# A change to a kernel

A Trainium2 kernel in Tile for eight cores. Each change is traced through the code before it is run; then its result is given, and at the end why.

## The inputs

From the reference program:

~~~python
kernel_name = 'mk_adj_preln_d1_adj_r2_369c6d'
~~~

The reference program's inputs, by name, type and shape, before any split over the cores:

~~~text
x: bfloat16 [64, 128, 128]
adj: bfloat16 [64, 128, 128]
L0_gnn_w_se: bfloat16 [3, 128]
L0_gnn_b_se: bfloat16 [3]
L0_gnn_conv1_w: bfloat16 [128, 128, 1]
L0_gnn_bn1_g: bfloat16 [128]
L0_gnn_bn1_b: bfloat16 [128]
L0_gnn_bn1_m: bfloat16 [128]
L0_gnn_bn1_v: bfloat16 [128]
L0_gnn_conv2_w: bfloat16 [128, 128, 17]
L0_gnn_bn2_g: bfloat16 [128]
L0_gnn_bn2_b: bfloat16 [128]
L0_gnn_bn2_m: bfloat16 [128]
L0_gnn_bn2_v: bfloat16 [128]
L0_gnn_w_msg: bfloat16 [128, 128]
L0_gnn_b_msg: bfloat16 [128]
L0_gnn_w_ih: bfloat16 [384, 256]
L0_gnn_b_ih: bfloat16 [384]
L0_gnn_w_hh: bfloat16 [384, 128]
L0_gnn_b_hh: bfloat16 [384]
~~~

## The kernel

This version passes the check below.

~~~python
import concourse.bass as bass
from concourse import mybir
from concourse.libnrt import PhysicalAddress, logical_to_physical_core_id, fabric_of
from concourse.masks import make_identity
BF = mybir.dt.bfloat16
F32 = mybir.dt.float32
ALU = mybir.AluOpType
ACT = mybir.ActivationFunctionType
EPS = 1e-5
def input_shard_spec():
    s = (("core_a", "core_b", "hbm"), None, None)
    return {"x": s, "adj": s}
def _phys_of(logical):
    for k in range(128):
        pa = PhysicalAddress.from_phys(k)
        if pa.to_logical() == logical:
            return pa
    raise AssertionError(logical)
def kernel(tc, ins, outs):
    nc = tc.nc
    P = "L0_gnn_"
    x, adj, out = ins["x"], ins["adj"], outs[0]
    w = {k[len(P):]: v for k, v in ins.items() if k.startswith(P)}
    from contextlib import ExitStack
    with ExitStack() as st:
        cp = st.enter_context(tc.sbuf_pool(name="cp", bufs=1))
        wk = st.enter_context(tc.sbuf_pool(name="wk", bufs=2))
        tp = st.enter_context(tc.psum_pool(name="tp", bufs=2))
        mm = st.enter_context(tc.psum_pool(name="mm", bufs=2))
        gp = st.enter_context(tc.psum_pool(name="gp", bufs=1))
        x_sb = [cp.tile([128, 4, 128], BF, name=f"x{c}") for c in range(2)]
        xp_sb = [cp.tile([128, 4, 128], BF, name=f"xp{c}") for c in range(2)]
        adj_sb = [cp.tile([128, 4, 128], BF, name=f"adj{c}") for c in range(2)]
        pr1 = cp.tile([16, 128], BF, name="pr1")
        pr2 = cp.tile([16, 128], BF, name="pr2")
        w1 = cp.tile([128, 128], BF, name="w1")
        w2 = cp.tile([128, 128 * 17], BF, name="w2")
        wmsg = cp.tile([128, 128], BF, name="wmsg")
        wse = cp.tile([4, 128], BF, name="wse")
        wih = cp.tile([128, 3, 256], BF, name="wih")
        whh = cp.tile([128, 3, 128], BF, name="whh")
        bmsg = cp.tile([1, 128], BF, name="bmsg")
        bse = cp.tile([128, 3], BF, name="bse")
        for c in range(2):
            nc.sync.dma_start(out=x_sb[c][:], in_=x[4 * c:4 * c + 4].rearrange("b n d -> n b d"))
        nc.scalar.dma_start(out=w1[:], in_=w["conv1_w"].rearrange("o i k -> o (i k)"))
        nc.scalar.dma_start(out=w2[:], in_=w["conv2_w"].rearrange("o i k -> o (i k)"))
        for i, n in enumerate(["bn2_g", "bn2_b", "bn2_m", "bn2_v"]):
            nc.sync.dma_start(out=pr1[4 + i:5 + i, :], in_=w[n][None, :])
        for i, n in enumerate(["bn1_g", "bn1_b", "bn1_m", "bn1_v"]):
            nc.gpsimd.dma_start(out=pr1[i:i + 1, :], in_=w[n][None, :])
        nc.sync.dma_start(out=wmsg[:], in_=w["w_msg"][:, :])
        for c in range(2):
            nc.sync.dma_start(out=adj_sb[c][:], in_=adj[4 * c:4 * c + 4].rearrange("b n m -> n b m"))
        ident = cp.tile([128, 128], BF, name="ident")
        make_identity(nc, ident[:])
        nc.gpsimd.memset(wse[:], 0.0)
        nc.gpsimd.dma_start(out=wse[0:3, :], in_=w["w_se"][:, :])
        nc.gpsimd.dma_start(out=bse[:], in_=w["b_se"][None, :].partition_broadcast(128) if False else w["b_se"][None, :].broadcast_to([128, 3]))
        nc.gpsimd.dma_start(out=bmsg[:], in_=w["b_msg"][None, :])
        nc.sync.dma_start(out=wih[:], in_=w["w_ih"].rearrange("(g o) i -> o g i", g=3))
        nc.sync.dma_start(out=whh[:], in_=w["w_hh"].rearrange("(g o) i -> o g i", g=3))
        nc.gpsimd.dma_start(out=pr2[0:3, :], in_=w["b_ih"].rearrange("(g o) -> g o", g=3))
        nc.gpsimd.dma_start(out=pr2[3:6, :], in_=w["b_hh"].rearrange("(g o) -> g o", g=3))
        for c in range(2):
            nc.sync.dma_start(
                out=xp_sb[c][:],
                in_=x[4 * c:4 * c + 4].rearrange("b n d -> (b n) d").rearrange("(p j) d -> p j d", j=4))
        h1p = cp.tile([128, 8, 144], BF, name="h1p")
        nc.gpsimd.memset(h1p[:, :, 0:8], 0.0)
        nc.gpsimd.memset(h1p[:, :, 136:144], 0.0)
        ones = cp.tile([1, 128], BF, name="ones")
        nc.gpsimd.memset(ones[:], 1.0)
        L = [cp.tile([128, 4, 8], BF, name=f"L{c}") for c in range(2)]
        R = [cp.tile([128, 4, 4, 8], BF, name=f"R{c}") for c in range(2)]
        for c in range(2):
            nc.gpsimd.memset(L[c][:], 0.0)
            nc.gpsimd.memset(L[c][:, :, 5:7], 1.0)
            nc.gpsimd.memset(R[c][:], 0.0)
            for j in range(4):
                nc.gpsimd.memset(R[c][:, j, j, 3:5], 1.0)
        xn = [cp.tile([128, 4, 128], BF, name=f"xn{c}") for c in range(2)]
        for c in range(2):
            st6 = wk.tile([128, 4, 6], F32, name="st6")
            mv = wk.tile([128, 4, 2], F32, name="mv")
            rs = wk.tile([128, 4], F32, name="rs")
            nm = wk.tile([128, 4], F32, name="nm")
            for b in range(4):
                nc.vector.bn_stats(st6[:, b, :], x_sb[c][:, b, :])
            for b in range(4):
                nc.vector.bn_aggr(mv[:, b, :], st6[:, b, :])
            nc.scalar.activation(rs[:], mv[:, :, 1], ACT.Ln, bias=EPS)
            nc.scalar.activation(rs[:], rs[:], ACT.Exp, scale=-0.5)
            nc.vector.scalar_tensor_tensor(nm[:], mv[:, :, 0], -1.0, rs[:], ALU.mult, ALU.mult)
            for b in range(4):
                if b % 2 == 0:
                    nc.vector.tensor_scalar(xn[c][:, b, :], x_sb[c][:, b, :], rs[:, b:b + 1], nm[:, b:b + 1], ALU.mult, ALU.add)
                else:
                    nc.scalar.activation(xn[c][:, b, :], x_sb[c][:, b, :], ACT.Relu, bias=nm[:, b:b + 1], scale=rs[:, b:b + 1])
        wmT = cp.tile([128, 132], BF, name="wmT")
        w1T = cp.tile([128, 128], BF, name="w1T")
        ps = tp.tile([128, 1024], BF, name="tps")
        nc.tensor.transpose(ps[:, 0:128], w1[:], ident[:])
        nc.tensor.transpose(ps[:, 128:256], wmsg[:], ident[:])
        nc.tensor.transpose(ps[:, 256:260], wse[:], ident[0:4, 0:4])
        nc.scalar.copy(w1T[:], ps[:, 0:128])
        nc.scalar.copy(wmT[:], ps[:, 128:260])
        prm1 = cp.tile([128, 8], F32, name="prm1")
        ps = tp.tile([128, 1024], BF, name="tps")
        nc.tensor.transpose(ps[:, 0:8], pr1[0:8, :], ident[0:8, 0:8])
        nc.vector.tensor_copy(prm1[:], ps[:, 0:8])
        sc = cp.tile([128, 4], F32, name="sc")
        v2 = prm1[:].rearrange("p (a k) -> p k a", k=4)
        nc.scalar.activation(sc[:, 0:2], v2[:, 3, :], ACT.Ln, bias=EPS)
        nc.scalar.activation(sc[:, 0:2], sc[:, 0:2], ACT.Exp, scale=-0.5)
        nc.vector.tensor_tensor(sc[:, 0:2], sc[:, 0:2], v2[:, 0, :], ALU.mult)
        nc.vector.tensor_tensor(sc[:, 2:4], sc[:, 0:2], v2[:, 2, :], ALU.mult)
        nc.vector.tensor_tensor(sc[:, 2:4], v2[:, 1, :], sc[:, 2:4], ALU.subtract)
        w2s = cp.tile([128, 128 * 17], BF, name="w2s")
        nc.vector.tensor_scalar(w2s[:], w2[:], sc[:, 1:2], None, ALU.mult)
        w2v = w2s[:].rearrange("p (i k) -> p k i", k=17)
        w2T = cp.tile([128, 17, 128], BF, name="w2T")
        hT = [cp.tile([128, 512], BF, name=f"hT{c}") for c in range(2)]
        def do_hT(c):
            ps = tp.tile([128, 1024], BF, name="tps")
            for b in range(4):
                nc.tensor.transpose(ps[:, b * 128:(b + 1) * 128], xn[c][:, b, :], ident[:])
            nc.vector.tensor_scalar(hT[c][:], ps[:, 0:512], 0.0, None, ALU.max)
        def do_conv1(c):
            pm = mm.tile([128, 512], F32, name="pm")
            nc.tensor.matmul(pm[:], w1T[:], hT[c][:], start=True, stop=True)
            nc.scalar.activation(
                h1p[:, 4 * c:4 * c + 4, 8:136], pm[:].rearrange("p (b n) -> p b n", b=4), ACT.Relu,
                bias=sc[:, 2:3], scale=sc[:, 0:1])
        def do_w2T(lo, hi):
            ps = tp.tile([128, 1024], BF, name="tps")
            for k in range(lo, hi):
                nc.tensor.transpose(ps[:, (k - lo) * 128:(k - lo + 1) * 128], w2v[:, k, :], ident[:])
            nc.scalar.copy(w2T[:, lo:hi, :].rearrange("p k o -> p (k o)"), ps[:, 0:(hi - lo) * 128])
        do_hT(0)
        do_hT(1)
        do_w2T(0, 8)
        do_conv1(0)
        do_w2T(8, 16)
        do_conv1(1)
        do_w2T(16, 17)
        xcT = [cp.tile([128, 512], BF, name=f"xcT{c}") for c in range(2)]
        def do_conv2(c):
            pm = mm.tile([128, 512], F32, name="pm")
            for k in range(17):
                nc.tensor.matmul(pm[:], w2T[:, k, :], h1p[:, 4 * c:4 * c + 4, k:k + 128], start=(k == 0), stop=False)
            nc.tensor.matmul(pm[:], ident[:], hT[c][:], start=False, stop=True)
            nc.scalar.activation(xcT[c][:], pm[:], ACT.Relu, bias=sc[:, 3:4], scale=1.0)
        msg = [cp.tile([128, 4, 128], BF, name=f"msg{c}") for c in range(2)]
        am = [cp.tile([128, 512], BF, name=f"am{c}") for c in range(2)]
        xnT = [cp.tile([128, 512], BF, name=f"xnT{c}") for c in range(2)]
        def do_msg(c):
            pm = mm.tile([128, 512], F32, name="pm")
            psx = mm.tile([128, 512], F32, name="psx", bufs=1) if False else None
            pv = pm[:].rearrange("p (b d) -> p b d", b=4)
            for b in range(4):
                nc.tensor.matmul(pv[:, b, :], ones[:], bmsg[:], start=(b == 0), stop=False)
            for b in range(4):
                nc.tensor.matmul(pv[:, b, :], hT[c][:, b * 128:(b + 1) * 128], wmT[:, 0:128], start=False, stop=(b == 3))
            nc.vector.tensor_scalar(msg[c][:], pv, 0.0, None, ALU.max)
            p2 = mm.tile([128, 512], F32, name="pm")
            for b in range(4):
                nc.tensor.matmul(p2[:, b * 4:b * 4 + 4], hT[c][:, b * 128:(b + 1) * 128], wmT[:, 128:132], start=(b == 0), stop=(b == 3))
            s = wk.tile([128, 4, 3], BF, name="s")
            sq3 = wk.tile([128, 4, 3], F32, name="sq3")
            sq = wk.tile([128, 4, 1], F32, name="sq")
            nc.vector.tensor_tensor(s[:], p2[:, 0:16].rearrange("p (b k) -> p b k", b=4)[:, :, 0:3],
                                    bse[:, None, :].broadcast_to([128, 4, 3]), ALU.add)
            nc.vector.tensor_tensor(sq3[:], s[:], s[:], ALU.mult)
            nc.vector.tensor_reduce(sq[:], sq3[:], mybir.AxisListType.X, ALU.add)
            Rd = R[c][:].rearrange("p i j k -> p (i j) k")[:, 0:16:5, :]
            nc.vector.tensor_scalar(L[c][:, :, 0:3], s[:], 2.0, None, ALU.mult)
            nc.vector.tensor_copy(Rd[:, :, 0:3], s[:])
            nc.vector.tensor_scalar(L[c][:, :, 3:4], sq[:], -1.0, None, ALU.mult)
            nc.vector.scalar_tensor_tensor(L[c][:, :, 4:5], sq[:], -1.0, L[c][:, :, 3:4], ALU.mult, ALU.subtract)
            nc.vector.tensor_copy(Rd[:, :, 5:7], L[c][:, :, 3:5])
            ps = tp.tile([128, 1024], BF, name="tps")
            nc.tensor.transpose(ps[0:32, 0:128], L[c][:].rearrange("p b k -> p (b k)"), ident[:])
            for j in range(4):
                nc.tensor.transpose(ps[0:32, 128 + j * 128:256 + j * 128], R[c][:, j, :, :].rearrange("p b k -> p (b k)"), ident[:])
            lr = wk.tile([32, 640], BF, name="lr")
            nc.vector.tensor_copy(lr[:], ps[0:32, 0:640])
            pd = mm.tile([128, 512], F32, name="pm")
            nc.tensor.matmul(pd[:], lr[:, 0:128], lr[:, 128:640], start=True, stop=True)
            ex = wk.tile([128, 512], BF, name="ex")
            nc.scalar.activation(ex[:], pd[:], ACT.Exp)
            pa = tp.tile([128, 1024], BF, name="tps")
            for b in range(4):
                nc.tensor.transpose(pa[:, b * 128:(b + 1) * 128], adj_sb[c][:, b, :], ident[:])
            nc.vector.tensor_tensor(am[c][:], ex[:], pa[:, 0:512], ALU.mult)
        def do_nmp(c):
            pm = mm.tile([128, 512], F32, name="pm")
            for b in range(4):
                nc.tensor.matmul(pm[:, b * 128:(b + 1) * 128], msg[c][:, b, :], am[c][:, b * 128:(b + 1) * 128], start=(b == 0), stop=(b == 3))
            nc.vector.tensor_copy(xnT[c][:], pm[:])
        do_msg(0)
        do_conv2(0)
        do_msg(1)
        do_nmp(0)
        do_conv2(1)
        do_nmp(1)
        gw = cp.tile([128, 9, 128], BF, name="gw")
        ps = tp.tile([128, 1024], BF, name="tps")
        for g in range(3):
            for hh in range(2):
                i = g * 2 + hh
                nc.tensor.transpose(ps[:, i * 128:(i + 1) * 128], wih[:, g, hh * 128:(hh + 1) * 128], ident[:])
        for g in range(2):
            nc.tensor.transpose(ps[:, (6 + g) * 128:(7 + g) * 128], whh[:, g, :], ident[:])
        nc.vector.tensor_copy(gw[:, 0:8, :].rearrange("p k o -> p (k o)"), ps[:])
        ps = tp.tile([128, 1024], BF, name="tps")
        nc.tensor.transpose(ps[:, 0:128], whh[:, 2, :], ident[:])
        nc.tensor.transpose(ps[:, 128:134], pr2[0:6, :], ident[0:6, 0:6])
        nc.vector.tensor_copy(gw[:, 8, :], ps[:, 0:128])
        gb6 = cp.tile([128, 6], F32, name="gb6")
        gb = cp.tile([128, 2], F32, name="gb")
        nc.vector.tensor_copy(gb6[:], ps[:, 128:134])
        nc.vector.tensor_tensor(gb[:], gb6[:, 0:2], gb6[:, 3:5], ALU.add)
        o_sb = [cp.tile([128, 512], BF, name=f"o{c}") for c in range(2)]
        def do_gru(c):
            pr = gp.tile([128, 512], F32, name="pr")
            pz = gp.tile([128, 512], F32, name="pz")
            pi = gp.tile([128, 512], F32, name="pi")
            ph = gp.tile([128, 512], F32, name="ph")
            nc.tensor.matmul(ph[:], gw[:, 8, :], hT[c][:], start=True, stop=True)
            nc.tensor.matmul(pr[:], gw[:, 6, :], hT[c][:], start=True, stop=False)
            nc.tensor.matmul(pr[:], gw[:, 1, :], xnT[c][:], start=False, stop=False)
            nc.tensor.matmul(pz[:], gw[:, 7, :], hT[c][:], start=True, stop=False)
            nc.tensor.matmul(pz[:], gw[:, 3, :], xnT[c][:], start=False, stop=False)
            nc.tensor.matmul(pi[:], gw[:, 5, :], xnT[c][:], start=True, stop=False)
            nc.tensor.matmul(pr[:], gw[:, 0, :], xcT[c][:], start=False, stop=True)
            nc.tensor.matmul(pi[:], gw[:, 4, :], xcT[c][:], start=False, stop=True)
            nc.tensor.matmul(pz[:], gw[:, 2, :], xcT[c][:], start=False, stop=True)
            r = wk.tile([128, 512], BF, name="r")
            z = wk.tile([128, 512], BF, name="z")
            t = wk.tile([128, 512], BF, name="t")
            u = wk.tile([128, 512], BF, name="u")
            n = wk.tile([128, 512], BF, name="n")
            d = wk.tile([128, 512], BF, name="d")
            nc.scalar.activation(r[:], pr[:], ACT.Sigmoid, bias=gb[:, 0:1])
            nc.vector.scalar_tensor_tensor(t[:], ph[:], gb6[:, 5:6], r[:], ALU.add, ALU.mult)
            nc.vector.tensor_tensor(u[:], pi[:], t[:], ALU.add)
            nc.scalar.activation(z[:], pz[:], ACT.Sigmoid, bias=gb[:, 1:2])
            nc.scalar.activation(n[:], u[:], ACT.Tanh, bias=gb6[:, 2:3])
            nc.vector.tensor_tensor(d[:], hT[c][:], n[:], ALU.subtract)
            nc.vector.tensor_tensor(d[:], d[:], z[:], ALU.mult)
            nc.vector.tensor_tensor(n[:], d[:], n[:], ALU.add)
            po = mm.tile([128, 512], F32, name="pm")
            nv = n[:].rearrange("p (q j) -> p j q", j=4)
            for j in range(4):
                nc.tensor.matmul(po[:, j * 128:(j + 1) * 128], nv[:, j, :], ident[:], start=(j == 0), stop=(j == 3))
            nc.vector.tensor_tensor(o_sb[c][:], po[:], xp_sb[c][:].rearrange("p j d -> p (j d)"), ALU.add)
        do_gru(0)
        do_gru(1)
        land = cp.tile([128, 2, 8, 512], BF, name="land")
        ov = out.rearrange("(r c b) n d -> c r (b n d)", r=8, c=2)
        fab = fabric_of("TRN2")
        with tc.collective(replica_groups=[list(range(8))], shared_outs=[land[:]], sems=2) as cc:
            for arm in tc.SwitchCoreId([mybir.EngineType.Pool, mybir.EngineType.SP], n=128):
                base = arm.logical - arm.logical % 8
                rank = arm.logical % 8
                tgt = _phys_of(base)
                def mask_from(pa):
                    return fab.reachable_engines(pa.rid, int(pa.se_id), tgt.rid, int(tgt.se_id))
                if rank:
                    for c in range(2):
                        cc.remote_dma(land[:, c, rank, :], o_sb[c][:], remote_sem=cc.sems[c],
                                      pid=tgt.pnc, routing_id=tgt.rid, dma_engine_mask=mask_from(arm.pa))
                else:
                    cc.wait_entry_barrier(synchronizes=[land[:]])
                    inc = sum(bin(mask_from(_phys_of(base + r))).count("1") for r in range(1, 8))
                    for c in range(2):
                        nc.sync.dma_start(out=ov[c, 0].rearrange("(p f) -> p f", p=128), in_=o_sb[c][:])
                        cc.wait_inc(cc.sems[c], inc, acquire=[land[:]])
                        nc.sync.dma_start(out=ov[c, 1:8].rearrange("r (p f) -> p r f", p=128), in_=land[:, c, 1:8, :])
~~~

## The check

Each version is built for the chip and then run in the instruction-level simulator with its race detector on. The run must end, and the outputs must be finite and agree with the reference within bounds. A version can fail by a data race, a semaphore race, a deadlock, NaN or inf, wrong values, a read of memory that it has not written, or a refusal by the build. The simulator fills memory that was never written with NaN and refuses most reads of bytes that still belong to an earlier tile. Tile gives a tile its slot at its first write; tiles of one tag take their slots in the order in which the code first writes them, while other ready work may be reordered; a deadlock over slots is found when the kernel is built.

## Change 1, to the kernel above

~~~diff
--- before.py
+++ after.py
@@ -1,12 +1,13 @@
-import concourse.bass as bass
+from contextlib import ExitStack
 from concourse import mybir
-from concourse.libnrt import PhysicalAddress, logical_to_physical_core_id, fabric_of
+from concourse.libnrt import PhysicalAddress, fabric_of
 from concourse.masks import make_identity
 BF = mybir.dt.bfloat16
 F32 = mybir.dt.float32
 ALU = mybir.AluOpType
 ACT = mybir.ActivationFunctionType
 EPS = 1e-5
+GROUPS = [(0, 512), (512, 256), (768, 256)]
 def input_shard_spec():
     s = (("core_a", "core_b", "hbm"), None, None)
     return {"x": s, "adj": s}
@@ -21,18 +22,19 @@
     P = "L0_gnn_"
     x, adj, out = ins["x"], ins["adj"], outs[0]
     w = {k[len(P):]: v for k, v in ins.items() if k.startswith(P)}
-    from contextlib import ExitStack
     with ExitStack() as st:
         cp = st.enter_context(tc.sbuf_pool(name="cp", bufs=1))
         wk = st.enter_context(tc.sbuf_pool(name="wk", bufs=2))
         tp = st.enter_context(tc.psum_pool(name="tp", bufs=2))
         mm = st.enter_context(tc.psum_pool(name="mm", bufs=2))
         gp = st.enter_context(tc.psum_pool(name="gp", bufs=1))
-        x_sb = [cp.tile([128, 4, 128], BF, name=f"x{c}") for c in range(2)]
-        xp_sb = [cp.tile([128, 4, 128], BF, name=f"xp{c}") for c in range(2)]
+        land = cp.tile([128, 4, 8, 256], BF, name="land")
+        cc = st.enter_context(
+            tc.collective(replica_groups=[list(range(8))], shared_outs=[land[:]], sems=len(GROUPS)))
+        x_sb = [cp.tile([128, 2, 2, 128], BF, name=f"x{c}") for c in range(2)]
         adj_sb = [cp.tile([128, 4, 128], BF, name=f"adj{c}") for c in range(2)]
-        pr1 = cp.tile([16, 128], BF, name="pr1")
-        pr2 = cp.tile([16, 128], BF, name="pr2")
+        pr1 = cp.tile([8, 128], BF, name="pr1")
+        pr2 = cp.tile([6, 128], BF, name="pr2")
         w1 = cp.tile([128, 128], BF, name="w1")
         w2 = cp.tile([128, 128 * 17], BF, name="w2")
         wmsg = cp.tile([128, 128], BF, name="wmsg")
@@ -41,31 +43,38 @@
         whh = cp.tile([128, 3, 128], BF, name="whh")
         bmsg = cp.tile([1, 128], BF, name="bmsg")
         bse = cp.tile([128, 3], BF, name="bse")
-        for c in range(2):
-            nc.sync.dma_start(out=x_sb[c][:], in_=x[4 * c:4 * c + 4].rearrange("b n d -> n b d"))
+        ident = cp.tile([128, 128], BF, name="ident")
+        warm = cp.tile([128, 512], BF, name="warm")
+        xf = x.rearrange("b n d -> (b n) d")
+        def load_x(c):
+            nc.sync.dma_start(
+                out=x_sb[c][:],
+                in_=xf[512 * c:512 * c + 512].rearrange("(s p j) d -> p s j d", s=2, j=2))
+        def load_row(q, t, i, name):
+            q.dma_start(out=t[i:i + 1, :], in_=w[name][None, :])
+        load_x(0)
+        nc.scalar.dma_start(out=w2[:], in_=w["conv2_w"].rearrange("o i k -> o (i k)"))
+        nc.vector.memset(warm[:], 0.0)
+        make_identity(nc, ident[:])
+        load_row(nc.sync, pr1, 7, "bn2_v")
+        load_row(nc.sync, pr1, 4, "bn2_g")
         nc.scalar.dma_start(out=w1[:], in_=w["conv1_w"].rearrange("o i k -> o (i k)"))
-        nc.scalar.dma_start(out=w2[:], in_=w["conv2_w"].rearrange("o i k -> o (i k)"))
-        for i, n in enumerate(["bn2_g", "bn2_b", "bn2_m", "bn2_v"]):
-            nc.sync.dma_start(out=pr1[4 + i:5 + i, :], in_=w[n][None, :])
+        load_x(1)
         for i, n in enumerate(["bn1_g", "bn1_b", "bn1_m", "bn1_v"]):
-            nc.gpsimd.dma_start(out=pr1[i:i + 1, :], in_=w[n][None, :])
-        nc.sync.dma_start(out=wmsg[:], in_=w["w_msg"][:, :])
-        for c in range(2):
-            nc.sync.dma_start(out=adj_sb[c][:], in_=adj[4 * c:4 * c + 4].rearrange("b n m -> n b m"))
-        ident = cp.tile([128, 128], BF, name="ident")
-        make_identity(nc, ident[:])
-        nc.gpsimd.memset(wse[:], 0.0)
-        nc.gpsimd.dma_start(out=wse[0:3, :], in_=w["w_se"][:, :])
-        nc.gpsimd.dma_start(out=bse[:], in_=w["b_se"][None, :].partition_broadcast(128) if False else w["b_se"][None, :].broadcast_to([128, 3]))
+            load_row(nc.gpsimd, pr1, i, n)
+        load_row(nc.sync, pr1, 5, "bn2_b")
+        load_row(nc.sync, pr1, 6, "bn2_m")
+        nc.vector.memset(wse[:], 0.0)
+        nc.sync.dma_start(out=wse[0:3, :], in_=w["w_se"][:, :])
+        nc.gpsimd.dma_start(out=wmsg[:], in_=w["w_msg"][:, :])
+        nc.gpsimd.dma_start(out=bse[:], in_=w["b_se"][None, :].broadcast_to([128, 3]))
         nc.gpsimd.dma_start(out=bmsg[:], in_=w["b_msg"][None, :])
+        nc.sync.dma_start(out=adj_sb[0][:], in_=adj[0:4].rearrange("b n m -> n b m"))
+        nc.sync.dma_start(out=whh[:], in_=w["w_hh"].rearrange("(g o) i -> o g i", g=3))
         nc.sync.dma_start(out=wih[:], in_=w["w_ih"].rearrange("(g o) i -> o g i", g=3))
-        nc.sync.dma_start(out=whh[:], in_=w["w_hh"].rearrange("(g o) i -> o g i", g=3))
-        nc.gpsimd.dma_start(out=pr2[0:3, :], in_=w["b_ih"].rearrange("(g o) -> g o", g=3))
-        nc.gpsimd.dma_start(out=pr2[3:6, :], in_=w["b_hh"].rearrange("(g o) -> g o", g=3))
-        for c in range(2):
-            nc.sync.dma_start(
-                out=xp_sb[c][:],
-                in_=x[4 * c:4 * c + 4].rearrange("b n d -> (b n) d").rearrange("(p j) d -> p j d", j=4))
+        nc.sync.dma_start(out=adj_sb[1][:], in_=adj[4:8].rearrange("b n m -> n b m"))
+        nc.sync.dma_start(out=pr2[0:3, :], in_=w["b_ih"].rearrange("(g o) -> g o", g=3))
+        nc.sync.dma_start(out=pr2[3:6, :], in_=w["b_hh"].rearrange("(g o) -> g o", g=3))
         h1p = cp.tile([128, 8, 144], BF, name="h1p")
         nc.gpsimd.memset(h1p[:, :, 0:8], 0.0)
         nc.gpsimd.memset(h1p[:, :, 136:144], 0.0)
@@ -79,53 +88,54 @@
             nc.gpsimd.memset(R[c][:], 0.0)
             for j in range(4):
                 nc.gpsimd.memset(R[c][:, j, j, 3:5], 1.0)
+        pw = mm.tile([128, 512], F32, name="pm")
+        for _ in range(9):
+            nc.tensor.matmul(pw[:], warm[:, 0:128], warm[:], start=True, stop=True)
         xn = [cp.tile([128, 4, 128], BF, name=f"xn{c}") for c in range(2)]
-        for c in range(2):
+        def do_ln(c):
+            xv = x_sb[c][:].rearrange("p s j d -> p (s j) d")
             st6 = wk.tile([128, 4, 6], F32, name="st6")
             mv = wk.tile([128, 4, 2], F32, name="mv")
             rs = wk.tile([128, 4], F32, name="rs")
             nm = wk.tile([128, 4], F32, name="nm")
             for b in range(4):
-                nc.vector.bn_stats(st6[:, b, :], x_sb[c][:, b, :])
+                nc.vector.bn_stats(st6[:, b, :], xv[:, b, :])
             for b in range(4):
                 nc.vector.bn_aggr(mv[:, b, :], st6[:, b, :])
-            nc.scalar.activation(rs[:], mv[:, :, 1], ACT.Ln, bias=EPS)
-            nc.scalar.activation(rs[:], rs[:], ACT.Exp, scale=-0.5)
+            nc.scalar.activation(rs[:], mv[:, :, 1], ACT.Sqrt, bias=EPS)
+            nc.vector.reciprocal(rs[:], rs[:])
             nc.vector.scalar_tensor_tensor(nm[:], mv[:, :, 0], -1.0, rs[:], ALU.mult, ALU.mult)
             for b in range(4):
                 if b % 2 == 0:
-                    nc.vector.tensor_scalar(xn[c][:, b, :], x_sb[c][:, b, :], rs[:, b:b + 1], nm[:, b:b + 1], ALU.mult, ALU.add)
+                    nc.vector.tensor_scalar(xn[c][:, b, :], xv[:, b, :], rs[:, b:b + 1], nm[:, b:b + 1], ALU.mult, ALU.add)
                 else:
-                    nc.scalar.activation(xn[c][:, b, :], x_sb[c][:, b, :], ACT.Relu, bias=nm[:, b:b + 1], scale=rs[:, b:b + 1])
+                    nc.scalar.activation(xn[c][:, b, :], xv[:, b, :], ACT.Relu, bias=nm[:, b:b + 1], scale=rs[:, b:b + 1])
+        hT = [cp.tile([128, 512], BF, name=f"hT{c}") for c in range(2)]
+        def do_hT(c):
+            ps = tp.tile([128, 1024], BF, name="tps")
+            pv = ps[:, 0:512].rearrange("p (s q j) -> p s j q", s=2, j=2)
+            for s in range(2):
+                for j in range(2):
+                    nc.tensor.transpose(pv[:, s, j, :], xn[c][:, 2 * s + j, :], ident[:])
+            nc.vector.tensor_scalar(hT[c][:], ps[:, 0:512], 0.0, None, ALU.max)
+        prm1 = cp.tile([128, 8], F32, name="prm1")
+        sc = cp.tile([128, 4], F32, name="sc")
+        w2s = cp.tile([128, 128 * 17], BF, name="w2s")
+        w1T = cp.tile([128, 128], BF, name="w1T")
         wmT = cp.tile([128, 132], BF, name="wmT")
-        w1T = cp.tile([128, 128], BF, name="w1T")
-        ps = tp.tile([128, 1024], BF, name="tps")
-        nc.tensor.transpose(ps[:, 0:128], w1[:], ident[:])
-        nc.tensor.transpose(ps[:, 128:256], wmsg[:], ident[:])
-        nc.tensor.transpose(ps[:, 256:260], wse[:], ident[0:4, 0:4])
-        nc.scalar.copy(w1T[:], ps[:, 0:128])
-        nc.scalar.copy(wmT[:], ps[:, 128:260])
-        prm1 = cp.tile([128, 8], F32, name="prm1")
-        ps = tp.tile([128, 1024], BF, name="tps")
-        nc.tensor.transpose(ps[:, 0:8], pr1[0:8, :], ident[0:8, 0:8])
-        nc.vector.tensor_copy(prm1[:], ps[:, 0:8])
-        sc = cp.tile([128, 4], F32, name="sc")
-        v2 = prm1[:].rearrange("p (a k) -> p k a", k=4)
-        nc.scalar.activation(sc[:, 0:2], v2[:, 3, :], ACT.Ln, bias=EPS)
-        nc.scalar.activation(sc[:, 0:2], sc[:, 0:2], ACT.Exp, scale=-0.5)
-        nc.vector.tensor_tensor(sc[:, 0:2], sc[:, 0:2], v2[:, 0, :], ALU.mult)
-        nc.vector.tensor_tensor(sc[:, 2:4], sc[:, 0:2], v2[:, 2, :], ALU.mult)
-        nc.vector.tensor_tensor(sc[:, 2:4], v2[:, 1, :], sc[:, 2:4], ALU.subtract)
-        w2s = cp.tile([128, 128 * 17], BF, name="w2s")
-        nc.vector.tensor_scalar(w2s[:], w2[:], sc[:, 1:2], None, ALU.mult)
         w2v = w2s[:].rearrange("p (i k) -> p k i", k=17)
         w2T = cp.tile([128, 17, 128], BF, name="w2T")
-        hT = [cp.tile([128, 512], BF, name=f"hT{c}") for c in range(2)]
-        def do_hT(c):
-            ps = tp.tile([128, 1024], BF, name="tps")
-            for b in range(4):
-                nc.tensor.transpose(ps[:, b * 128:(b + 1) * 128], xn[c][:, b, :], ident[:])
-            nc.vector.tensor_scalar(hT[c][:], ps[:, 0:512], 0.0, None, ALU.max)
+        def do_bn():
+            ps = tp.tile([128, 1024], BF, name="tps")
+            nc.tensor.transpose(ps[:, 0:8], pr1[0:8, :], ident[0:8, 0:8])
+            nc.vector.tensor_copy(prm1[:], ps[:, 0:8])
+            v2 = prm1[:].rearrange("p (a k) -> p k a", k=4)
+            nc.scalar.activation(sc[:, 0:2], v2[:, 3, :], ACT.Sqrt, bias=EPS)
+            nc.vector.reciprocal(sc[:, 0:2], sc[:, 0:2])
+            nc.vector.tensor_tensor(sc[:, 0:2], sc[:, 0:2], v2[:, 0, :], ALU.mult)
+            nc.vector.tensor_scalar(w2s[:], w2[:], sc[:, 1:2], None, ALU.mult)
+            nc.vector.tensor_tensor(sc[:, 2:4], sc[:, 0:2], v2[:, 2, :], ALU.mult)
+            nc.vector.tensor_tensor(sc[:, 2:4], v2[:, 1, :], sc[:, 2:4], ALU.subtract)
         def do_conv1(c):
             pm = mm.tile([128, 512], F32, name="pm")
             nc.tensor.matmul(pm[:], w1T[:], hT[c][:], start=True, stop=True)
@@ -136,33 +146,29 @@
             ps = tp.tile([128, 1024], BF, name="tps")
             for k in range(lo, hi):
                 nc.tensor.transpose(ps[:, (k - lo) * 128:(k - lo + 1) * 128], w2v[:, k, :], ident[:])
-            nc.scalar.copy(w2T[:, lo:hi, :].rearrange("p k o -> p (k o)"), ps[:, 0:(hi - lo) * 128])
-        do_hT(0)
-        do_hT(1)
-        do_w2T(0, 8)
-        do_conv1(0)
-        do_w2T(8, 16)
-        do_conv1(1)
-        do_w2T(16, 17)
-        xcT = [cp.tile([128, 512], BF, name=f"xcT{c}") for c in range(2)]
-        def do_conv2(c):
+            nc.vector.tensor_copy(w2T[:, lo:hi, :].rearrange("p k o -> p (k o)"), ps[:, 0:(hi - lo) * 128])
+        def do_wsmall():
+            ps = tp.tile([128, 1024], BF, name="tps")
+            nc.tensor.transpose(ps[:, 0:128], w1[:], ident[:])
+            nc.scalar.copy(w1T[:], ps[:, 0:128])
+            ps = tp.tile([128, 1024], BF, name="tps")
+            nc.tensor.transpose(ps[:, 0:128], wmsg[:], ident[:])
+            nc.tensor.transpose(ps[:, 128:132], wse[:], ident[0:4, 0:4])
+            nc.scalar.copy(wmT[:], ps[:, 0:132])
+        xcT = cp.tile([128, 1024], BF, name="xcT")
+        def hcols(lo, n):
+            return hT[lo // 512][:, lo % 512:lo % 512 + n]
+        def do_conv2(lo, n):
             pm = mm.tile([128, 512], F32, name="pm")
+            b0, b1 = lo // 128, (lo + n) // 128
             for k in range(17):
-                nc.tensor.matmul(pm[:], w2T[:, k, :], h1p[:, 4 * c:4 * c + 4, k:k + 128], start=(k == 0), stop=False)
-            nc.tensor.matmul(pm[:], ident[:], hT[c][:], start=False, stop=True)
-            nc.scalar.activation(xcT[c][:], pm[:], ACT.Relu, bias=sc[:, 3:4], scale=1.0)
+                nc.tensor.matmul(pm[:, 0:n], w2T[:, k, :], h1p[:, b0:b1, k:k + 128], start=(k == 0), stop=False)
+            nc.tensor.matmul(pm[:, 0:n], ident[:], hcols(lo, n), start=False, stop=True)
+            nc.scalar.activation(xcT[:, lo:lo + n], pm[:, 0:n], ACT.Relu, bias=sc[:, 3:4], scale=1.0)
         msg = [cp.tile([128, 4, 128], BF, name=f"msg{c}") for c in range(2)]
         am = [cp.tile([128, 512], BF, name=f"am{c}") for c in range(2)]
-        xnT = [cp.tile([128, 512], BF, name=f"xnT{c}") for c in range(2)]
-        def do_msg(c):
-            pm = mm.tile([128, 512], F32, name="pm")
-            psx = mm.tile([128, 512], F32, name="psx", bufs=1) if False else None
-            pv = pm[:].rearrange("p (b d) -> p b d", b=4)
-            for b in range(4):
-                nc.tensor.matmul(pv[:, b, :], ones[:], bmsg[:], start=(b == 0), stop=False)
-            for b in range(4):
-                nc.tensor.matmul(pv[:, b, :], hT[c][:, b * 128:(b + 1) * 128], wmT[:, 0:128], start=False, stop=(b == 3))
-            nc.vector.tensor_scalar(msg[c][:], pv, 0.0, None, ALU.max)
+        xnT = cp.tile([128, 1024], BF, name="xnT")
+        def do_s(c):
             p2 = mm.tile([128, 512], F32, name="pm")
             for b in range(4):
                 nc.tensor.matmul(p2[:, b * 4:b * 4 + 4], hT[c][:, b * 128:(b + 1) * 128], wmT[:, 128:132], start=(b == 0), stop=(b == 3))
@@ -174,11 +180,12 @@
             nc.vector.tensor_tensor(sq3[:], s[:], s[:], ALU.mult)
             nc.vector.tensor_reduce(sq[:], sq3[:], mybir.AxisListType.X, ALU.add)
             Rd = R[c][:].rearrange("p i j k -> p (i j) k")[:, 0:16:5, :]
-            nc.vector.tensor_scalar(L[c][:, :, 0:3], s[:], 2.0, None, ALU.mult)
-            nc.vector.tensor_copy(Rd[:, :, 0:3], s[:])
+            nc.gpsimd.tensor_scalar(L[c][:, :, 0:3], s[:], 2.0, None, ALU.mult)
+            nc.gpsimd.tensor_copy(Rd[:, :, 0:3], s[:])
             nc.vector.tensor_scalar(L[c][:, :, 3:4], sq[:], -1.0, None, ALU.mult)
             nc.vector.scalar_tensor_tensor(L[c][:, :, 4:5], sq[:], -1.0, L[c][:, :, 3:4], ALU.mult, ALU.subtract)
             nc.vector.tensor_copy(Rd[:, :, 5:7], L[c][:, :, 3:5])
+        def do_dist(c):
             ps = tp.tile([128, 1024], BF, name="tps")
             nc.tensor.transpose(ps[0:32, 0:128], L[c][:].rearrange("p b k -> p (b k)"), ident[:])
             for j in range(4):
@@ -193,74 +200,82 @@
             for b in range(4):
                 nc.tensor.transpose(pa[:, b * 128:(b + 1) * 128], adj_sb[c][:, b, :], ident[:])
             nc.vector.tensor_tensor(am[c][:], ex[:], pa[:, 0:512], ALU.mult)
+        def do_msg(c):
+            pm = mm.tile([128, 512], F32, name="pm")
+            pv = pm[:].rearrange("p (b d) -> p b d", b=4)
+            nc.tensor.matmul(pv, ones[:], bmsg[:, None, :].broadcast_to([1, 4, 128]), start=True, stop=False)
+            for b in range(4):
+                nc.tensor.matmul(pv[:, b, :], hT[c][:, b * 128:(b + 1) * 128], wmT[:, 0:128], start=False, stop=(b == 3))
+            nc.vector.tensor_scalar(msg[c][:], pv, 0.0, None, ALU.max)
         def do_nmp(c):
             pm = mm.tile([128, 512], F32, name="pm")
             for b in range(4):
                 nc.tensor.matmul(pm[:, b * 128:(b + 1) * 128], msg[c][:, b, :], am[c][:, b * 128:(b + 1) * 128], start=(b == 0), stop=(b == 3))
-            nc.vector.tensor_copy(xnT[c][:], pm[:])
-        do_msg(0)
-        do_conv2(0)
-        do_msg(1)
-        do_nmp(0)
-        do_conv2(1)
-        do_nmp(1)
+            nc.vector.tensor_copy(xnT[:, 512 * c:512 * c + 512], pm[:])
         gw = cp.tile([128, 9, 128], BF, name="gw")
-        ps = tp.tile([128, 1024], BF, name="tps")
-        for g in range(3):
-            for hh in range(2):
-                i = g * 2 + hh
-                nc.tensor.transpose(ps[:, i * 128:(i + 1) * 128], wih[:, g, hh * 128:(hh + 1) * 128], ident[:])
-        for g in range(2):
-            nc.tensor.transpose(ps[:, (6 + g) * 128:(7 + g) * 128], whh[:, g, :], ident[:])
-        nc.vector.tensor_copy(gw[:, 0:8, :].rearrange("p k o -> p (k o)"), ps[:])
-        ps = tp.tile([128, 1024], BF, name="tps")
-        nc.tensor.transpose(ps[:, 0:128], whh[:, 2, :], ident[:])
-        nc.tensor.transpose(ps[:, 128:134], pr2[0:6, :], ident[0:6, 0:6])
-        nc.vector.tensor_copy(gw[:, 8, :], ps[:, 0:128])
         gb6 = cp.tile([128, 6], F32, name="gb6")
         gb = cp.tile([128, 2], F32, name="gb")
-        nc.vector.tensor_copy(gb6[:], ps[:, 128:134])
-        nc.vector.tensor_tensor(gb[:], gb6[:, 0:2], gb6[:, 3:5], ALU.add)
-        o_sb = [cp.tile([128, 512], BF, name=f"o{c}") for c in range(2)]
-        def do_gru(c):
-            pr = gp.tile([128, 512], F32, name="pr")
-            pz = gp.tile([128, 512], F32, name="pz")
-            pi = gp.tile([128, 512], F32, name="pi")
-            ph = gp.tile([128, 512], F32, name="ph")
-            nc.tensor.matmul(ph[:], gw[:, 8, :], hT[c][:], start=True, stop=True)
-            nc.tensor.matmul(pr[:], gw[:, 6, :], hT[c][:], start=True, stop=False)
-            nc.tensor.matmul(pr[:], gw[:, 1, :], xnT[c][:], start=False, stop=False)
-            nc.tensor.matmul(pz[:], gw[:, 7, :], hT[c][:], start=True, stop=False)
-            nc.tensor.matmul(pz[:], gw[:, 3, :], xnT[c][:], start=False, stop=False)
-            nc.tensor.matmul(pi[:], gw[:, 5, :], xnT[c][:], start=True, stop=False)
-            nc.tensor.matmul(pr[:], gw[:, 0, :], xcT[c][:], start=False, stop=True)
-            nc.tensor.matmul(pi[:], gw[:, 4, :], xcT[c][:], start=False, stop=True)
-            nc.tensor.matmul(pz[:], gw[:, 2, :], xcT[c][:], start=False, stop=True)
-            r = wk.tile([128, 512], BF, name="r")
-            z = wk.tile([128, 512], BF, name="z")
-            t = wk.tile([128, 512], BF, name="t")
-            u = wk.tile([128, 512], BF, name="u")
-            n = wk.tile([128, 512], BF, name="n")
-            d = wk.tile([128, 512], BF, name="d")
-            nc.scalar.activation(r[:], pr[:], ACT.Sigmoid, bias=gb[:, 0:1])
-            nc.vector.scalar_tensor_tensor(t[:], ph[:], gb6[:, 5:6], r[:], ALU.add, ALU.mult)
-            nc.vector.tensor_tensor(u[:], pi[:], t[:], ALU.add)
-            nc.scalar.activation(z[:], pz[:], ACT.Sigmoid, bias=gb[:, 1:2])
-            nc.scalar.activation(n[:], u[:], ACT.Tanh, bias=gb6[:, 2:3])
-            nc.vector.tensor_tensor(d[:], hT[c][:], n[:], ALU.subtract)
-            nc.vector.tensor_tensor(d[:], d[:], z[:], ALU.mult)
-            nc.vector.tensor_tensor(n[:], d[:], n[:], ALU.add)
+        def do_gw():
+            ps = tp.tile([128, 1024], BF, name="tps")
+            for g in range(3):
+                for hh in range(2):
+                    i = g * 2 + hh
+                    nc.tensor.transpose(ps[:, i * 128:(i + 1) * 128], wih[:, g, hh * 128:(hh + 1) * 128], ident[:])
+            for g in range(2):
+                nc.tensor.transpose(ps[:, (6 + g) * 128:(7 + g) * 128], whh[:, g, :], ident[:])
+            nc.vector.tensor_copy(gw[:, 0:8, :].rearrange("p k o -> p (k o)"), ps[:])
+            ps = tp.tile([128, 1024], BF, name="tps")
+            nc.tensor.transpose(ps[:, 0:128], whh[:, 2, :], ident[:])
+            nc.tensor.transpose(ps[:, 128:134], pr2[0:6, :], ident[0:6, 0:6])
+            nc.scalar.copy(gw[:, 8, :], ps[:, 0:128])
+            nc.scalar.copy(gb6[:], ps[:, 128:134])
+            nc.vector.tensor_tensor(gb[:], gb6[:, 0:2], gb6[:, 3:5], ALU.add)
+        o_sb = cp.tile([128, 4, 2, 128], BF, name="o_sb")
+        ov = out.rearrange("(r c) n d -> r (c n) d", r=8).rearrange("r (s p j) d -> s r p j d", s=4, j=2)
+        fab = fabric_of("TRN2")
+        def gates_early(lo, n):
+            g = {k: gp.tile([128, 512], F32, name=k) for k in ("ph", "pr", "pz", "pi")}
+            h, m = hcols(lo, n), xnT[:, lo:lo + n]
+            nc.tensor.matmul(g["ph"][:, 0:n], gw[:, 8, :], h, start=True, stop=True)
+            nc.tensor.matmul(g["pr"][:, 0:n], gw[:, 6, :], h, start=True, stop=False)
+            nc.tensor.matmul(g["pz"][:, 0:n], gw[:, 7, :], h, start=True, stop=False)
+            nc.tensor.matmul(g["pr"][:, 0:n], gw[:, 1, :], m, start=False, stop=False)
+            nc.tensor.matmul(g["pz"][:, 0:n], gw[:, 3, :], m, start=False, stop=False)
+            nc.tensor.matmul(g["pi"][:, 0:n], gw[:, 5, :], m, start=True, stop=False)
+            hb = wk.tile([128, 512], BF, name="hb")
+            nc.scalar.activation(hb[:, 0:n], g["ph"][:, 0:n], ACT.Identity, bias=gb6[:, 5:6])
+            g["hb"] = hb
+            return g
+        def gates_late(g, lo, n):
+            xc = xcT[:, lo:lo + n]
+            pr, pz, pi = g["pr"][:, 0:n], g["pz"][:, 0:n], g["pi"][:, 0:n]
+            nc.tensor.matmul(pr, gw[:, 0, :], xc, start=False, stop=True)
+            nc.tensor.matmul(pz, gw[:, 2, :], xc, start=False, stop=True)
+            nc.tensor.matmul(pi, gw[:, 4, :], xc, start=False, stop=False)
+            r, z, zc, zh, t, nn, q = (wk.tile([128, 512], BF, name=k) for k in ("r", "z", "zc", "zh", "t", "nn", "q"))
+            nc.scalar.activation(r[:, 0:n], pr, ACT.Sigmoid, bias=gb[:, 0:1])
+            nc.vector.tensor_tensor(t[:, 0:n], g["hb"][:, 0:n], r[:, 0:n], ALU.mult)
+            nc.scalar.activation(z[:, 0:n], pz, ACT.Sigmoid, bias=gb[:, 1:2])
+            nc.tensor.matmul(pi, ident[:], t[:, 0:n], start=False, stop=True)
+            nc.vector.tensor_scalar(zc[:, 0:n], z[:, 0:n], -1.0, 1.0, ALU.mult, ALU.add)
+            nc.vector.tensor_tensor(zh[:, 0:n], z[:, 0:n], hcols(lo, n), ALU.mult)
+            nc.scalar.activation(nn[:, 0:n], pi, ACT.Tanh, bias=gb6[:, 2:3])
+            nc.vector.tensor_tensor(q[:, 0:n], nn[:, 0:n], zc[:, 0:n], ALU.mult)
             po = mm.tile([128, 512], F32, name="pm")
-            nv = n[:].rearrange("p (q j) -> p j q", j=4)
-            for j in range(4):
-                nc.tensor.matmul(po[:, j * 128:(j + 1) * 128], nv[:, j, :], ident[:], start=(j == 0), stop=(j == 3))
-            nc.vector.tensor_tensor(o_sb[c][:], po[:], xp_sb[c][:].rearrange("p j d -> p (j d)"), ALU.add)
-        do_gru(0)
-        do_gru(1)
-        land = cp.tile([128, 2, 8, 512], BF, name="land")
-        ov = out.rearrange("(r c b) n d -> c r (b n d)", r=8, c=2)
-        fab = fabric_of("TRN2")
-        with tc.collective(replica_groups=[list(range(8))], shared_outs=[land[:]], sems=2) as cc:
+            ns = n // 256
+            pv = po[:, 0:n].rearrange("p (s j d) -> p s j d", s=ns, j=2)
+            for i, t_ in enumerate((zh, q)):
+                tv = t_[:, 0:n].rearrange("p (s q j) -> p s j q", s=ns, j=2)
+                for s in range(ns):
+                    for j in range(2):
+                        nc.tensor.matmul(pv[:, s, j, :], tv[:, s, j, :], ident[:],
+                                         start=(i == 0 and s == 0 and j == 0), stop=(i == 1 and s == ns - 1 and j == 1))
+            s0 = lo // 256
+            xs = x_sb[s0 // 2][:, s0 % 2:s0 % 2 + ns, :, :]
+            nc.vector.tensor_tensor(o_sb[:, s0:s0 + ns, :, :], pv, xs, ALU.add)
+        def gather(i, lo, n):
+            s0, ns = lo // 256, n // 256
+            mine = o_sb[:, s0:s0 + ns, :, :]
             for arm in tc.SwitchCoreId([mybir.EngineType.Pool, mybir.EngineType.SP], n=128):
                 base = arm.logical - arm.logical % 8
                 rank = arm.logical % 8
@@ -268,13 +283,46 @@
                 def mask_from(pa):
                     return fab.reachable_engines(pa.rid, int(pa.se_id), tgt.rid, int(tgt.se_id))
                 if rank:
-                    for c in range(2):
-                        cc.remote_dma(land[:, c, rank, :], o_sb[c][:], remote_sem=cc.sems[c],
-                                      pid=tgt.pnc, routing_id=tgt.rid, dma_engine_mask=mask_from(arm.pa))
+                    cc.remote_dma(land[:, s0:s0 + ns, rank, :],
+                                  mine.rearrange("p s j d -> p s (j d)"), remote_sem=cc.sems[i],
+                                  pid=tgt.pnc, routing_id=tgt.rid, dma_engine_mask=mask_from(arm.pa))
                 else:
-                    cc.wait_entry_barrier(synchronizes=[land[:]])
+                    cc.wait_entry_barrier(synchronizes=[land[:, s0:s0 + ns]])
                     inc = sum(bin(mask_from(_phys_of(base + r))).count("1") for r in range(1, 8))
-                    for c in range(2):
-                        nc.sync.dma_start(out=ov[c, 0].rearrange("(p f) -> p f", p=128), in_=o_sb[c][:])
-                        cc.wait_inc(cc.sems[c], inc, acquire=[land[:]])
-                        nc.sync.dma_start(out=ov[c, 1:8].rearrange("r (p f) -> p r f", p=128), in_=land[:, c, 1:8, :])
+                    for s in range(s0, s0 + ns):
+                        nc.sync.dma_start(out=ov[s, 0], in_=o_sb[:, s, :, :])
+                    cc.wait_inc(cc.sems[i], inc, acquire=[land[:, s0:s0 + ns]])
+                    for s in range(s0, s0 + ns):
+                        nc.sync.dma_start(out=ov[s, 1:8].rearrange("r p j d -> p r (j d)"), in_=land[:, s, 1:8, :])
+        do_ln(0)
+        do_bn()
+        do_wsmall()
+        do_hT(0)
+        do_ln(1)
+        do_conv1(0)
+        do_hT(1)
+        do_w2T(0, 8)
+        do_w2T(8, 16)
+        do_w2T(16, 17)
+        do_conv1(1)
+        do_s(0)
+        do_s(1)
+        do_msg(0)
+        do_conv2(*GROUPS[0])
+        do_dist(0)
+        do_dist(1)
+        do_gw()
+        do_nmp(0)
+        g0 = gates_early(*GROUPS[0])
+        do_msg(1)
+        do_nmp(1)
+        do_conv2(*GROUPS[1])
+        gates_late(g0, *GROUPS[0])
+        gather(0, *GROUPS[0])
+        g1 = gates_early(*GROUPS[1])
+        do_conv2(*GROUPS[2])
+        gates_late(g1, *GROUPS[1])
+        gather(1, *GROUPS[1])
+        g2 = gates_early(*GROUPS[2])
+        gates_late(g2, *GROUPS[2])
+        gather(2, *GROUPS[2])
~~~

### Trace

1. Hunks in order.
   - Header: adds `GROUPS = [(0, 512), (512, 256), (768, 256)]` and trims imports.
   - Tiles: `land` becomes `[128, 4, 8, 256]`, and the collective opens early with 3 semaphores. `x_sb` becomes `[128, 2, 2, 128]`, `xp_sb` goes, `pr1`/`pr2` shrink to 8 and 6 rows, and `warm` is new.
   - Loads: reordered over sync, scalar and gpsimd; x is read as `(s p j)`.
   - Warm-up: nine matmuls into one `pm` tile.
   - Layer norm and batch norm: Sqrt plus reciprocal replace Ln/Exp.
   - `do_hT`: transposes into a view of `tps` with a step of 2.
   - Weights: `do_wsmall` uses two `tps` tiles, and the `do_w2T` copy moves to VectorE.
   - Conv2 takes `(lo, n)`; `xcT` and `xnT` become single 1024-column tiles.
   - Messages: `do_msg` is split, two writes move to GpSimd, and the bias is one broadcast matmul.
   - GRU: split into early and late halves, with new `wk` tags `hb, zc, zh, nn, q`.
   - Gather: three SwitchCoreId blocks, one semaphore each.

2. Space. `tp` 2 + `mm` 2 + `gp` 4 tags x 1 = 8 banks of 2 KiB, which is all of PSUM. `land` stays at 4·8·256·2 = 16,384 bytes per partition. Dropping `xp_sb` frees 2 KiB, `warm` adds 1 KiB, and the new `wk` tags are 2 KiB each. Far below the limit.

3. Row numbering. Does `(s p j)` agree with the reference order? Partition p of `x_sb[c]` holds row 512c + 256s + 2p + j. `xn[c][:, 2 * s + j, :]` keeps that. The wanted `hT` column is 256s + 2q + j, and `ps[:, 0:512].rearrange("p (s q j) -> p s j q", s=2, j=2)` names exactly those columns. As an access pattern the permutation is correct: s=0, j=1, q=0 is column 1, and s=1, j=1, q=127 is column 511.

4. How does TensorE write that pattern? The output of `nc.tensor.transpose(pv[:, s, j, :], xn[c][:, 2 * s + j, :], ident[:])` is bf16, 128 elements with a step of 2 slots. The Trainium skill's PSUM page states that a PE transpose of 2-byte elements fills one 4-byte word with each two elements: the first takes the half its address names, the second takes the other half of that word whatever its own address. It names a stepped output as one that lands elsewhere.
   - s=0, j=0: q=0 goes to slot 0. q=1 is addressed to slot 2 but goes to slot 1. q=2 goes to slot 4 and q=3 to slot 5.
   - s=0, j=1: q=0 is addressed to slot 1 and goes there. q=1 is addressed to slot 3 but goes to slot 0. Both overwrite what j=0 put in that word.
   - Middle, q=64 and 65: j=0 fills slots 128 and 129, and j=1 fills them again.
   - Last, q=126 and 127: word 252/253 is filled twice, while 254/255 gets nothing.
   Every second word of columns 0–511 is therefore unwritten, and the s=1 half repeats this from 256.

5. Does a later line fill those words? The next instruction is `nc.vector.tensor_scalar(hT[c][:], ps[:, 0:512], 0.0, None, ALU.max)`, which reads all 512 columns. Nothing lies between. The `tps` tiles in code order are `do_bn`, the `w1` tile, the `wmsg` tile, then `do_hT(0)`: it likely reuses the `w1` tile's bank. That tile wrote columns 0–127 only. Slots 2 and 3 would then still hold `w1` data, and slots 130 and 131 would have had no write from any tile. Both kinds are bytes this tile has not written.

6. Are the other 2-byte transposes affected? `ps[:, 0:8]`, `ps[:, 128:132]`, `ps[:, 128:134]` and all 128-wide blocks are unit step, even in count, and start on 4-byte boundaries. `wse` is padded from 3 to 4 rows, so that count is even too. Only `do_hT` is stepped.

7. Does the output reorder share the problem? `nc.tensor.matmul(pv[:, s, j, :], tv[:, s, j, :], ident[:]` writes fp32 contiguously and steps only the stationary operand. The pair rule does not reach it.

8. `po` accumulation. For n=512, `start` is true only at i=0, s=0, j=0. That clears the bank's bits, the other three zh blocks overwrite, and the four q blocks add. Result: z·h + (1−z)·n. For n=256, ns=1 and two blocks run per pass. `pi` opens with gw 5, adds gw 4, then `t` through `ident`; alone in its bank, it keeps its bits.

9. Slot order on `gp`. `gates_early` for g1 needs the four banks that g0's activations release. `gates_late(g0, ...)` precedes it in the code and waits on nothing from g1. No cycle there. `pw` has no reader, so its slot frees after the ninth matmul.

10. New operands. `nc.gpsimd.tensor_scalar(L[c][:, :, 0:3], s[:], ...)` and the `Rd` copy touch SBUF only, as GpSimd requires. The transposes in `do_dist` come later and Tile orders them. `x_sb[s0 // 2][:, s0 % 2:s0 % 2 + ns]` gives tile 0 [0:2], tile 1 [0:1], tile 1 [1:2]: in range.

11. Gather. Group 0 sends `land[:, 0:2, rank, :]`, shape [128, 2, 256]; groups 1 and 2 send s=2 and s=3. Each semaphore has one wait for `inc`, the sum over seven senders' masks, and one remote DMA per sender. The stores cover s = 0..3 for ranks 0 and 1–7. The entry barrier is now waited on three times with disjoint slices. How that helper treats repeats is left out, so no verdict rests on it.

12. Weighing. The only fault that the printed lines settle is in `do_hT`: a step-2 bf16 transpose leaves alternate PSUM words unwritten on every schedule, and the VectorE read meets them at once, before any output exists. A build check on the stepped output could come earlier, but none is shown. Some doubt remains whether the check follows the word pairing. Forecast: a read of memory that this tile never wrote, at the first `do_hT`.

Verdict before the run: it reads memory that it has not written, or goes out of bounds (chance of passing: 42 in 100).

### Result

The version was refused by the build.

~~~text
AssertionError: expected contiguous dims after the partition dim: ap=[[8192, 128], [2048, 2], [1, 256]]
~~~

## Trying a fix

The build refuses an access pattern with a 128-partition dim of step 8192, then [2048, 2] and [1, 256]. Only group 0's `land[:, s0:s0 + ns, rank, :]` gives that: a row of `land` holds 4·8·256 = 8192 elements, one `s` is 8·256 = 2048, and `ns` is 2. A rank's two runs of 256 thus lie 2048 apart, where contiguous dims are required. The change set this off by shaping `land` as `[128, 4, 8, 256]` and sending two `s` in one `cc.remote_dma`. One repair is to give each rank one run of `n` elements per group. Cutting `land` by group, then rank, does so and keeps the `synchronizes=` and `acquire=` ranges contiguous; rank-first would not. The separate fault named in steps 4 and 5, the stepped `do_hT` transpose, is also mended.

~~~diff
--- before.py
+++ after.py
@@ -29,5 +29,5 @@
         mm = st.enter_context(tc.psum_pool(name="mm", bufs=2))
         gp = st.enter_context(tc.psum_pool(name="gp", bufs=1))
-        land = cp.tile([128, 4, 8, 256], BF, name="land")
+        land = cp.tile([128, 8192], BF, name="land")
         cc = st.enter_context(
             tc.collective(replica_groups=[list(range(8))], shared_outs=[land[:]], sems=len(GROUPS)))
@@ -114,9 +114,9 @@
         def do_hT(c):
             ps = tp.tile([128, 1024], BF, name="tps")
-            pv = ps[:, 0:512].rearrange("p (s q j) -> p s j q", s=2, j=2)
-            for s in range(2):
-                for j in range(2):
-                    nc.tensor.transpose(pv[:, s, j, :], xn[c][:, 2 * s + j, :], ident[:])
-            nc.vector.tensor_scalar(hT[c][:], ps[:, 0:512], 0.0, None, ALU.max)
+            for b in range(4):
+                nc.tensor.transpose(ps[:, b * 128:(b + 1) * 128], xn[c][:, b, :], ident[:])
+            nc.vector.tensor_scalar(
+                hT[c][:].rearrange("p (s q j) -> p s q j", s=2, j=2),
+                ps[:, 0:512].rearrange("p (s j q) -> p s q j", s=2, j=2), 0.0, None, ALU.max)
         prm1 = cp.tile([128, 8], F32, name="prm1")
         sc = cp.tile([128, 4], F32, name="sc")
@@ -277,4 +277,6 @@
             s0, ns = lo // 256, n // 256
             mine = o_sb[:, s0:s0 + ns, :, :]
+            base_col, end_col = 8 * lo, 8 * (lo + n)
+            landed = land[:, base_col:end_col].rearrange("p (r s f) -> p s r f", r=8, s=ns)
             for arm in tc.SwitchCoreId([mybir.EngineType.Pool, mybir.EngineType.SP], n=128):
                 base = arm.logical - arm.logical % 8
@@ -284,15 +286,15 @@
                     return fab.reachable_engines(pa.rid, int(pa.se_id), tgt.rid, int(tgt.se_id))
                 if rank:
-                    cc.remote_dma(land[:, s0:s0 + ns, rank, :],
-                                  mine.rearrange("p s j d -> p s (j d)"), remote_sem=cc.sems[i],
+                    cc.remote_dma(land[:, base_col + rank * n:base_col + (rank + 1) * n],
+                                  mine.rearrange("p s j d -> p (s j d)"), remote_sem=cc.sems[i],
                                   pid=tgt.pnc, routing_id=tgt.rid, dma_engine_mask=mask_from(arm.pa))
                 else:
-                    cc.wait_entry_barrier(synchronizes=[land[:, s0:s0 + ns]])
+                    cc.wait_entry_barrier(synchronizes=[land[:, base_col:end_col]])
                     inc = sum(bin(mask_from(_phys_of(base + r))).count("1") for r in range(1, 8))
                     for s in range(s0, s0 + ns):
                         nc.sync.dma_start(out=ov[s, 0], in_=o_sb[:, s, :, :])
-                    cc.wait_inc(cc.sems[i], inc, acquire=[land[:, s0:s0 + ns]])
+                    cc.wait_inc(cc.sems[i], inc, acquire=[land[:, base_col:end_col]])
                     for s in range(s0, s0 + ns):
-                        nc.sync.dma_start(out=ov[s, 1:8].rearrange("r p j d -> p r (j d)"), in_=land[:, s, 1:8, :])
+                        nc.sync.dma_start(out=ov[s, 1:8].rearrange("r p j d -> p r (j d)"), in_=landed[:, s - s0, 1:8, :])
         do_ln(0)
         do_bn()
~~~

Each remote destination is now one run of 512 or 256 elements, the source likewise, and the groups tile 4096 + 2048 + 2048 = 8192 columns without overlap. The stores read the same rank and `s` from the new places. The transposes fill whole words, and VectorE interleaves them while writing `hT`. What remains is the entry barrier, waited on three times, and any fault that the early refusal hid; a pass is somewhat more likely than not. Chance of passing: 66 in 100.

The patched version passed the check.

The run confirms that the build accepts the new operands and that the whole program passes; the patched version was not run on a chip. The patch cures the fault: the same bytes reach the first core through a contiguous destination. The three groups and their sends stay; the interleave moves from the TensorE output to the VectorE write in `do_hT`. That hunk was not run alone, so the run does not prove that the check needed it.

## Why change 1 failed

The deciding rule comes from the message: after the partition dim, this operand must be contiguous. The first kernel met it with `land[:, c, rank, :]`, where both indexed dims stood outside one run of 512.

A second fault, which no run tested alone, has its rule on the Trainium skill's PSUM page: a PE transpose of 2-byte elements fills whole words in pairs, so unit-step runs of even length that start on a 4-byte boundary land as addressed, and a stepped output does not.

On a chip. The build refuses this version, so no program exists and nothing reaches a chip.

The trace in hindsight. Step 11 went wrong. It wrote "Group 0 sends `land[:, 0:2, rank, :]`, shape [128, 2, 256]" and checked semaphores and coverage, but never the strides. The tile shape was printed, so the gap left by the indexed `rank` between `s` and the last dim could be seen. That `cc.remote_dma` would accept it was assumed; the contiguous slice that it replaced was the hint. Step 12 then let the `do_hT` finding alone decide, and its forecast of an unwritten read did not come about: the build refused the version before any run.

Steps 4 and 5 hold, but the build stopped before the fault they name could be run. The patched version does not have it: it transposes into unit-step blocks `ps[:, b * 128:(b + 1) * 128]` and reorders in the VectorE instruction that writes `hT`.

To carry over. When a change gives the landing buffer of a `cc.remote_dma` a new layout, write out the strides of each operand for every group size: an indexed dim between a slice of more than one element and the last dim leaves a gap, and this builder wants contiguous dims after the partition.
